# A change to a kernel

A Trainium2 kernel in raw Bass. Each change is traced through the code before it is run; then its result is given, and at the end why.

## The inputs

From the reference program:

~~~python
kernel_name = 'mk_adj_ffn_d1_adj_r2_c212f1'
_drawn_inputs = setup_inputs
def setup_inputs(seed: int=0):
    np.random.seed(seed)
    _w = jnp.asarray
    def _rec_inputs():
        import jax
        import jax.numpy as jnp
        _gk = jax.random.key(seed)
        x = -0.0005207 + 1.001 * jax.random.normal(jax.random.fold_in(_gk, 1), (16, 512, 128), jnp.float32)
        _a = jax.random.bernoulli(jax.random.fold_in(_gk, 2), 0.00390625, (16, 512, 512))
        _a = jnp.logical_or(_a, jnp.swapaxes(_a, -1, -2))
        _a = jnp.logical_or(_a, jnp.eye(512, dtype=bool))
        adj = _a.astype(jnp.int32)
        return (x, adj)
    x, adj = _rec_inputs()
    def _L0_gnn_setup():
        import jax, jax.numpy as jnp
        import numpy as np
        B, N, F_IN, F_OUT, H = (8, 512, 128, 128, 4)
        HD = F_OUT // H
        NEG_SLOPE = 0.2
        key = jax.random.key(seed)
        k1, k2, k3 = jax.random.split(key, 3)
        x = jax.random.normal(k1, (B, N, F_IN), dtype=jnp.float32)
        adj = jnp.ones((B, N, N), dtype=jnp.int32)
        W = jax.random.normal(k2, (F_IN, F_OUT), dtype=jnp.float32) / np.sqrt(F_IN)
        a = jax.random.normal(k3, (H, 2 * HD), dtype=jnp.float32) * np.sqrt(2.0 / (H + 2 * HD))
        return {'x': x, 'adj': adj, 'W': W, 'a': a}
    _L0_gnn_all = _L0_gnn_setup()
    _L0_gnn_in = {k: v for k, v in _L0_gnn_all.items() if k in ('W', 'a')}
    del _L0_gnn_all
    def _L0_ffn_setup():
        import jax, jax.numpy as jnp
        import numpy as np
        B, S, D, H, E, K = (8, 4096, 128, 512, 8, 2)
        key = jax.random.key(seed)
        ks = jax.random.split(key, 7)
        s_in = 1.0 / np.sqrt(D)
        s_hid = 1.0 / np.sqrt(H)
        return {'x': jax.random.normal(ks[0], (B, S, D), dtype=jnp.float32), 'Wg': jax.random.uniform(ks[1], (E, D), jnp.float32, -s_in, s_in), 'bg': jax.random.uniform(ks[2], (E,), jnp.float32, -s_in, s_in), 'W1': jax.random.uniform(ks[3], (E, H, D), jnp.float32, -s_in, s_in), 'b1': jax.random.uniform(ks[4], (E, H), jnp.float32, -s_in, s_in), 'W2': jax.random.uniform(ks[5], (E, D, H), jnp.float32, -s_hid, s_hid), 'b2': jax.random.uniform(ks[6], (E, D), jnp.float32, -s_hid, s_hid)}
    _L0_ffn_all = _L0_ffn_setup()
    _L0_ffn_in = {k: v for k, v in _L0_ffn_all.items() if k in ('Wg', 'bg', 'W1', 'b1', 'W2', 'b2')}
    del _L0_ffn_all
    return {'x': x, 'adj': adj, 'L0_gnn_W': _L0_gnn_in['W'], 'L0_gnn_a': _L0_gnn_in['a'], 'L0_ffn_Wg': _L0_ffn_in['Wg'], 'L0_ffn_bg': _L0_ffn_in['bg'], 'L0_ffn_W1': _L0_ffn_in['W1'], 'L0_ffn_b1': _L0_ffn_in['b1'], 'L0_ffn_W2': _L0_ffn_in['W2'], 'L0_ffn_b2': _L0_ffn_in['b2']}
def setup_inputs(seed=0):
    import zlib
    import numpy as np
    out = dict(_drawn_inputs(seed))
    spreads = {}
    factors = {'L0_ffn_b1': 4.41, 'L0_ffn_b2': 3.514}
    for name, (base, spread) in spreads.items():
        noise = np.random.default_rng([zlib.crc32(name.encode()), seed]).standard_normal(out[name].shape)
        drawn = base * np.exp(spread * noise) if base else spread * noise
        out[name] = jnp.asarray(drawn.astype(out[name].dtype))
    for name, factor in factors.items():
        out[name] = (out[name] * factor).astype(out[name].dtype)
    return out
~~~

## The kernel

This version passes the check below. Parts that the changes do not touch are left out, as marked.

~~~python
from contextlib import ExitStack
import concourse.bass as bass
from concourse import mybir
ALU = mybir.AluOpType
ACT = mybir.ActivationFunctionType
AX = mybir.AxisListType
F32 = mybir.dt.float32
BF16 = mybir.dt.bfloat16
FP16 = mybir.dt.float16
I32 = mybir.dt.int32
U16 = mybir.dt.uint16
U8 = mybir.dt.uint8
FP8 = mybir.dt.float8e4
P = 128
NB = 16
N = 512
D = 128
NT = N // P
H = 4
HD = D // H
E = 8
HID = 512
NC = HID // P
TOK = NB * N
TILES = TOK // P
EPS = 1e-5
# ... lines 27 to 29 left out
BLK = 256
# ... lines 31 to 35 left out
ROW = D + 2
XSCALE = 1024.0
C_ID, C_TRI, C_SEL, C_MASK, C_REV, C_BASE, C_TOK, C_IOTA, C_HALF, C_ONE = range(10)
# ... lines 39 to 49 left out
        for part in range(3):
# ... lines 51 to 59 left out
class Batch:
    def __init__(self, base, i=None, unroll=2):
        self.p, self.q, self.o = base % 2, base % 4, base % 8
        if i is None:
            self.n, self.h, self.f = base, base // 2, base // 4
        else:
            self.n, self.h = i * unroll + base, i * (unroll // 2) + base // 2
            self.f = i * (unroll // 4) + base // 4
def ge(eng, sem, value):
    if isinstance(value, int) and value <= 0:
        return
    eng.wait_ge(sem, value)
def hold(eng, sem, value, turns):
    if isinstance(value, int) and value <= 0:
# ... lines 74 to 79 stand in the diff
    def did(self, ins):
        self.k += 1
        ins.then_inc(self.sem, 1)
    def now(self):
        return self.n * self.per + self.k
    def wait(self):
        self.eng.wait_ge(self.sem, self.now())
    def after(self, k):
        self.eng.wait_ge(self.sem, self.n * self.per + k)
# ... lines 89 to 94 stand in the diff
        def sb(name, shape, dt=F32):
            return ctx.enter_context(nc.sbuf_tensor(name, shape, dt))
        def ps(name, shape, dt=F32):
            return ctx.enter_context(nc.psum_tensor(name, shape, dt))
        def sem(name):
# ... lines 100 to 103 left out
        def C(k, rows=P):
            return cst[0:rows, _O[k]:_O[k] + _W[k]]
        ident = C(C_ID)
# ... lines 107 to 111 left out
        xr = sb("xr", [P, TILES, D])
# ... lines 113 to 122 stand in the diff
        s2c = sb("s2c", [P, 2, NT, H])
        rows = sb("rows", [P, 2, N], BF16)
# ... lines 125 to 135 left out
        att = sb("att", [P, NT, D])
# ... lines 137 to 140 left out
        xn2 = sb("xn2", [P, NT, D])
# ... lines 142 to 153 left out
        PR = sb("PR", [P, 2, TILES])
# ... lines 155 to 159 left out
        rowt = sb("rowt", [P, 2, NT, ROW])
        Wr = sb("Wr", [P, D])
        WT = sb("WT", [P, D])
        acol = sb("acol", [P, 2])
        Am = sb("Am", [P, 2 * H])
        Wa = sb("Wa", [P, 2 * H])
# ... lines 166 to 177 stand in the diff
            .rearrange("p (a g t n w) -> p a g t n w", a=2, g=PAIRS, t=NT, w=2)
        G8 = G[:, 0].rearrange("p h t n -> p (h t n)").bitcast(FP8) \
            .rearrange("p (a g t n w) -> p a g t n w", a=2, g=PAIRS, t=NT, w=2)
# ... lines 181 to 197 stand in the diff
        bidx = sb("bidx", [P, 8, BT], I32)
        yin = adji[:, :, :, :].rearrange("p a t n -> p (a t n)").bitcast(F32) \
            .rearrange("p (b t k d) -> p b t k d", b=4, k=2, d=D)
        bank = [ps(f"bank{k}", [P, 512]) for k in range(8)]
        zb = [bank[0], bank[1], bank[0], bank[1]]
        Ob = [bank[2], bank[3]]
        TR = bank[4]
# ... lines 205 to 218 left out
        Up = [[bank[0], bank[1]], [bank[2], bank[3]]]
        XTp = [bank[4][:, :].bitcast(FP16)[:, 0:2 * BLK].rearrange("p (q n) -> p q n", q=2),
# ... lines 221 to 229 stand in the diff
            ln2 rstd2 nb2_ready xn2_ready x2T_ready xn2T_ready gate_ready route_steps dm_ready place_steps ed_ready rank_ready
            hi_ready lo_ready scattered0 scattered1 tab_steps ends_ready tab_ready pads_ready
            ld_rows0 ld_rows1 ld_rows2 ld_rows3 bt_ready xt_ready up_ready hid_ready split_steps down_ready y_ready
            bidx_ready back0 back1 back2 back3 ld_y0 ld_y1 ld_y2 ld_y3 first_ready second_ready final_ready stored0 stored1 stored2 stored3 pool_turns dve_turns pe_turns"""
        S = {n: sem(n) for n in names.split()}
# ... lines 235 to 240 left out
        xd = x.rearrange("b (t p) d -> p (b t) d", p=P)
# ... lines 242 to 259 stand in the diff
        def steps(eng, body):
            for s in range(-3, BLOCKS):
                body(lambda k, s=s: Batch(s + k) if 0 <= s + k < BLOCKS else None)
        def pad_rows(eng, experts):
            eng.wait_ge(S["ends_ready"], 1)
            for e in experts:
                r = eng.value_load(cnti[0:1, 0, e:e + 1], min_val=e * CAP, max_val=e * CAP + TOK)
                eng.dma_start(xs[bass.ds(r, BLK), :].rearrange("(t p) w -> p t w", p=P), padrow[:, :, :]) \
                   .then_inc(S["pads_ready"], 16)
# ... lines 269 to 296 stand in the diff
            sp.wait_ge(S["tab_ready"], 1)
            sp.wait_ge(S["pads_ready"], 16 * (E + 1))
            sp.wait_ge(scattered[0], 16 * 2 * NT * NB // 2)
            sp.wait_ge(scattered[1], 16 * 2 * NT * NB // 2)
# ... lines 301 to 317 left out
            for k in range(4):
                sp.wait_ge(stored[k], 16 * 4)
        @block.gpsimd
        def _(pool):
            def rstd(name, mv, rs, B, ready, scale=1.0):
                hold(pool, ready, B.n * LN_STEPS + LN_STEPS, S["pool_turns"])
                c = Chain(pool, S[name], 2, B.n)
                c.did(pool.tensor_scalar(rs[:, :], mv[:, :, 1], scale ** -2, EPS * scale ** -2,
# ... lines 326 to 335 stand in the diff
                rstd("rstd2", mv2, rs2, Q, S["ln2"], XSCALE)
# ... lines 337 to 343 left out
            def scatter(Z, j):
# ... lines 345 to 347 left out
                for k in range(2):
                    pool.indirect_dma_start(
                        xs, bass.IndirectOffsetOnAxis(ap=idx[:, Z.p, k, j:j + 1], axis=0),
                        rowt[:, Z.p, j, :], None).then_inc(scattered[Z.p], 16)
            def low_rows(Q):
                hold(pool, S["hi_ready"], Q.n + 1, S["pool_turns"])
                pool.tensor_tensor(rowt[:, Q.p, :, D // 2:D].bitcast(FP16), xn2[:, :, :],
                                   rowt[:, Q.p, :, 0:D // 2].bitcast(FP16), ALU.subtract) \
                    .then_inc(S["lo_ready"], 1)
            def add(R, half):
                hold(pool, S["att_steps"], R.n * ATT_STEPS + 2 * half + 2, S["pool_turns"])
# ... lines 359 to 389 stand in the diff
                for t in range(BT):
                    pool.indirect_dma_start(
                        ybuf, bass.IndirectOffsetOnAxis(ap=bidx[:, B.o, t:t + 1], axis=0),
                        ysb[:, B.q, t, :], None, bounds_check=2 * TOK - 1, oob_is_err=False) \
                        .then_inc(back[B.q], 16)
# ... lines 395 to 406 stand in the diff
                    ge(act, S["o_ready"], (M.n - 1) * NT)
                if k % NT == 0:
                    act.wait_ge(S["z_ready"], M.n * H + h + 1)
# ... lines 410 to 423 stand in the diff
                ge(act, S["lo_ready"], Q.n)
                normalise(xn2, xr[:, bass.ds(Q.n * NT, NT), :], rs2, nb2, S["xn2_ready"])
            def copy_xT(F):
                act.wait_ge(S["xT_ready"], F.n + 1)
                ge(act, S["h_ready"], F.n)
                act.activation(xnT[:, :], TR[:, :], ACT.Copy).then_inc(S["xnT_ready"], 1)
# ... lines 430 to 450 left out
            def body(at):
                p1, p0, m2, m3, m4 = at(1), at(0), at(-2), at(-3), at(-4)
                if p1:
                    normalised(p1)
                if m4:
                    weights(m4)
                if p0:
                    sign(p0, 0)
                    exponentials(p0)
                if m3:
                    copy_x2T(m3)
                    high_rows(m3)
                if p0:
                    sign(p0, 2)
                if p1:
                    copy_xT(p1)
                if p0:
                    sign(p0, 4)
                    sign(p0, 6)
                    sign(p0, 8)
                    sign(p0, 10)
                    sign(p0, 12)
                if p1:
                    copy_rows(p1)
                if p0:
# ... lines 476 to 482 stand in the diff
                    act.wait_ge(S["bt_ready"], X.n + 1)
                    ge(act, S["up_ready"], (X.n - 1) * NC)
                    act.activation(xt[:, X.p], XTp[X.p], ACT.Copy).then_inc(S["xt_ready"], 1)
# ... lines 486 to 497 left out
            def first(n, q, k):
                act.wait_ge(ld_y[k], q * 16 + 16)
                for j in range(NT):
                    act.activation(yin[:, k, j, 0, :], yin[:, k, j, 0, :], ACT.Copy,
                                   scale=PR[:, 0, bass.ds(n * NT + j, 1)]).then_inc(S["first_ready"], 1)
# ... lines 503 to 512 left out
                    store(q * 4 + k - 1, (k - 1) % 4)
# ... lines 514 to 519 stand in the diff
                dve.tensor_copy(dst[:, :], src).then_inc(S["const_ready"], 1)
            dve.memset(rows[:, :, :], 0.0).then_inc(S["const_ready"], 1)
            dve.tensor_copy(carry[:, :], C(C_BASE)).then_inc(S["const_ready"], 1)
            dve.memset(padrow[:, :, 0:D], 0.0).then_inc(S["const_ready"], 1)
# ... lines 524 to 584 stand in the diff
                dve.scalar_tensor_tensor(nb[:, :], mv[:, :, 0], -1.0, rs[:, :], ALU.mult, ALU.mult).then_inc(nb_ready, 1)
# ... lines 586 to 603 left out
            def residual(R, half):
                ts = slice(2 * half, 2 * half + 2)
# ... lines 606 to 608 left out
            def attention(R, half):
                c = Chain(dve, S["att_steps"], ATT_STEPS, R.n)
                c.k = 2 * half
                ts = slice(2 * half, 2 * half + 2)
                dve.wait_ge(S["sum_ready"], R.n * 2 + half + 1)
                ge(dve, S["x1_ready"], R.n * 2 + half - 1)
                c.did(dve.reciprocal(rec[:, ts, :], T[:, ts, :, 0, HD]))
                c.wait()
# ... lines 617 to 632 stand in the diff
                hold(dve, S["x1_ready"], R.n * 2 + half + 1, S["dve_turns"])
# ... lines 634 to 641 stand in the diff
                st = Chain(dve, S["s_steps"], S_STEPS, F.n)
                dve.wait_ge(S["h_ready"], F.n + 1)
# ... lines 644 to 751 left out
            def indices(Z):
                pc = Chain(dve, S["place_steps"], PLACE_STEPS, Z.n)
                pc.k = 9
# ... lines 755 to 761 stand in the diff
                    route(m4, 8)
                if m3:
                    shift2(m3)
                if m2:
# ... lines 766 to 773 stand in the diff
                    difference(m4)
# ... lines 775 to 801 left out
                if m1:
# ... lines 803 to 816 stand in the diff
                    edges(p0)
                if m3:
                    route(m3, 2)
                if p0:
# ... lines 821 to 826 stand in the diff
                    route(m3, 4)
# ... lines 828 to 835 left out
                if p0:
# ... lines 837 to 844 stand in the diff
                t.did(ins)
# ... lines 846 to 851 stand in the diff
            step(dve.tensor_copy(cnt[:, 1, :], cnti[:, 1, :]))
            cur = 1
            for d in (1, 2, 4):
# ... lines 855 to 860 stand in the diff
            step(dve.tensor_reduce(tf[:, 0, :], cube[:, :, :], AX.X, ALU.add))
# ... lines 862 to 866 left out
            step(dve.tensor_scalar(tab[:, 0, :], tf[:, 4, :], float(E * CAP), None, ALU.min))
# ... lines 868 to 873 stand in the diff
                c = Chain(dve, S["split_steps"], 2, U.n)
                c.did(dve.tensor_copy(hp[:, U.q, 0], h32[:, U.p]))
                c.wait()
                c.did(dve.tensor_tensor(hp[:, U.q, 1], h32[:, U.p], hp[:, U.q, 0], ALU.subtract))
            def work(at):
                U, Y = at(2), at(0)
# ... lines 880 to 893 left out
            def second(n, q, k):
# ... lines 895 to 902 left out
                dve.tensor_tensor(yk[:, :, 1, :], yk[:, :, 1, :], yk[:, :, 0, :], ALU.add).then_inc(S["final_ready"], 1)
# ... lines 904 to 907 left out
# ... lines 908 to 934 stand in the diff
# ... lines 935 to 977 left out
            def gate(Q):
                pe.wait_ge(S["xn2T_ready"], Q.n + 1)
                for j in range(NT):
                    last = mm(gp[:, j, :], xn2T[:, j * P:(j + 1) * P], WgT[:, :], start=True, stop=True)
# ... lines 982 to 992 left out
            def ranks(Z):
# ... lines 994 to 998 left out
                for j in range(NT):
                    last = mm(totp, onesb[:, :], sel[:, j, :], start=(j == 0), stop=(j == NT - 1),
                              skip_group_check=True)
# ... lines 1002 to 1007 stand in the diff
                        pe.wait_ge(S["xnT_ready"], m1.n + 1)
# ... lines 1009 to 1075 left out
                    broadcast(p0, 1)
# ... lines 1077 to 1083 stand in the diff
            def layers(at):
                X, U, Y = at(3), at(2), at(0)
                if X:
                    pe.wait_ge(ld_rows[X.q], X.f * 16 + 16)
                    ge(pe, S["xt_ready"], X.n - 1)
                    xv = xb[:, X.q, :, 0:D].bitcast(FP16).rearrange("p t (q d) -> p t q d", q=2)
                    for q in range(2):
                        for t in range(BT):
                            last = pe.transpose(XTp[X.p][:, q, t * P:(t + 1) * P], xv[:, t, q, :], identh[:, :])
# ... lines 1093 to 1098 stand in the diff
                        o = Up[U.p][c // 2][:, (c % 2) * BLK:(c % 2 + 1) * BLK]
                        for n, (wq, xq) in enumerate(((0, 0), (0, 1), (1, 0))):
                            w = W1h[:, wq, bass.ds(ex, 1), c * P:(c + 1) * P].rearrange("p e h -> p (e h)")
                            last = mm(o, w, xt[:, U.p, xq, :], start=(n == 0), stop=(n == 2))
# ... lines 1103 to 1108 stand in the diff
                        w = [W2h[:, q, bass.ds(ey, 1), c, :].rearrange("p e d -> p (e d)") for q in range(2)]
                        for n, (hq, wq) in enumerate(((0, 0), (1, 0), (0, 1))):
                            for t in range(BT):
                                last = mm(Yp[Y.p][:, t, :], hp[:, Y.q, hq, c, t * P:(t + 1) * P], w[wq],
                                          start=(c == 0 and n == 0 and t == 0),
                                          stop=(c == NC - 1 and n == 2), skip_group_check=True)
                    last.then_inc(S["down_ready"], 1)
# ... lines 1116 to 1118 left out
def kernel(**inputs):
# ... lines 1120 to 1124 left out
    for name in _INS:
# ... lines 1126 to 1131 stand in the diff
    arrays["in_const"] = constants(np)
# ... lines 1133 to 1137 left out
~~~

## The check

Each version is built for the chip and then run in the instruction-level simulator with its race detector on. The run must end, and the outputs must be finite and agree with the reference within bounds. A version can fail by a data race, a semaphore race, a deadlock, NaN or inf, wrong values, a read of memory that it has not written, or a refusal by the build. The simulator fills memory that was never written with NaN and refuses most reads of bytes that still belong to an earlier tile.

## Change 1, to the kernel above

~~~diff
--- before.py
+++ after.py
@@ -74,6 +74,8 @@
         return
     eng.wait_ge(sem, value)
     eng.sem_inc(turns, 1)
+def tail(B):
+    return isinstance(B.n, int) and B.n >= TAIL
 class Chain:
     def __init__(self, eng, sem, per, n):
         self.eng, self.sem, self.per, self.n, self.k = eng, sem, per, n, 0
@@ -89,6 +91,11 @@
 SIGNS = H * NT
 PAIRS = H // 2
 EDGE = 0x8181
+GROUPS = [(0, 1), (1, 1)] + [(b, 2) for b in range(2, NB, 2)]
+LN1_DONE = [2 * NT * sum(n for _, n in GROUPS[:g + 1]) for g in range(len(GROUPS))]
+TAIL = NB - 2
+SCALE1, SCALE2 = 12, 17
+PIECES = 4
 LN_STEPS, S_STEPS, MX_STEPS, ARG_STEPS, X_STEPS, ATT_STEPS, ROUTE_STEPS, PLACE_STEPS = 8, 5, 2, 6, 2, 4, 13, 10
 def build(nc, x, adj, W, a, Wg, bg, W1, b1, W2, b2, const, out):
     with ExitStack() as ctx:
@@ -113,10 +120,10 @@
         adji = sb("adji", [P, 2, NT, N], I32)
         edge = sb("edge", [P, 2, NT, N], U16)
         G = sb("G", [P, 2, H, NT, N], BF16)
-        mv1 = sb("mv1", [P, NT, 2])
-        bs1 = sb("bs1", [P, NT, 6])
-        rs1 = sb("rs1", [P, NT])
-        nb1 = sb("nb1", [P, NT])
+        mv1 = sb("mv1", [P, TILES, 2])
+        bs1 = sb("bs1", [P, TILES, 6])
+        rs1 = sb("rs1", [P, TILES])
+        nb1 = sb("nb1", [P, TILES])
         xn = sb("xn", [P, NT, D])
         xnT = sb("xnT", [P, N])
         s3 = sb("s3", [P, NT, 3, 8])
@@ -166,12 +173,13 @@
         Wgr = sb("Wgr", [E, D])
         WgT = sb("WgT", [P, E])
         bgb = sb("bgb", [P, E])
-        b1r = sb("b1r", [E * NC, P])
+        b1r = sb("b1r", [P, E * NC])
         b1s = sb("b1s", [P, E * NC])
         b2b = sb("b2b", [P, E, D])
         W1h = sb("W1h", [P, 2, E, HID], FP16)
         W2h = sb("W2h", [P, 2, E, NC, D], FP16)
         sc = sb("sc", [P, 16])
+        top = sb("top", [P, 4])
         Gw = G[:, 0].rearrange("p h t n -> p (h t n)").bitcast(U16) \
             .rearrange("p (a g t n) -> p a g t n", a=2, g=PAIRS, t=NT)
         Gs = G[:, 0].rearrange("p h t n -> p (h t n)").bitcast(U8) \
@@ -181,17 +189,19 @@
         edge8 = edge[:, :, :, :].rearrange("p a t n -> p (a t n)").bitcast(FP8) \
             .rearrange("p (a t n w) -> p a t n w", a=2, t=NT, w=2)[:, :, :, :, 0]
         Gf = G[:, :, :, :, :].rearrange("p a h t n -> p (a h t n)").bitcast(F32)
-        W1r = Gf[:, 0:E * NC * D].rearrange("p (t d) -> p t d", d=D)
-        W2r = Gf[:, E * NC * D:2 * E * NC * D].rearrange("p (e h) -> p e h", h=HID)
+        W2r = Gf[:, 0:E * NC * D]
+        W1r = Gf[:, E * NC * D:2 * E * NC * D]
+        W1f = W1h[:, :, :, :].rearrange("p q e h -> p q (e h)")
+        W2f = W2h[:, :, :, :, :].rearrange("p q e c d -> p q (e c d)")
         tf = sb("tf", [P, 8, TAB])
         cube = sb("cube", [P, TAB, E])
         cnt = sb("cnt", [P, 6, E])
         cnti = sb("cnti", [P, 2, E], I32)
         tab = sb("tab", [P, 2, TAB], I32)
         padrow = sb("padrow", [P, BT, ROW])
-        h32 = Gf[:, 0:2 * NC * BLK].rearrange("p (a c n) -> p a c n", a=2, c=NC)
-        hp = G[:, :, :, :, :].rearrange("p a h t n -> p (a h t n)")[:, 4 * NC * BLK:12 * NC * BLK] \
-            .bitcast(FP16).rearrange("p (a q c n) -> p a q c n", a=4, q=2, c=NC)
+        h32 = sb("h32", [P, 2, NC, BLK])
+        hp = G[:, 1].rearrange("p h t n -> p (h t n)").bitcast(FP16) \
+            .rearrange("p (a q c n) -> p a q c n", a=4, q=2, c=NC)
         xb = sb("xb", [P, 4, BT, ROW])
         xt = sb("xt", [P, 2, 2, BLK], FP16)
         ysb = sb("ysb", [P, 4, BT, D])
@@ -221,9 +231,9 @@
                bank[5][:, :].bitcast(FP16)[:, 0:2 * BLK].rearrange("p (q n) -> p q n", q=2)]
         Yp = [bank[6][:, 0:BT * D].rearrange("p (t d) -> p t d", d=D),
               bank[7][:, 0:BT * D].rearrange("p (t d) -> p t d", d=D)]
-        names = """ld_const ld_small ld_w1 ld_w2 ld_x0 ld_x1 ld_adj0 ld_adj1
-            const_ready prep_step prep_pe prep_act w_pe w_act w_dve scale_ready small_ready
-            ln1 rstd1 nb1_ready xn_ready xT_ready xnT_ready h_ready s_steps sT_ready rows_ready mx_steps S_ready
+        names = """ld_const ld_small ld_w1 ld_w2 ld_x0 ld_x1 ld_x2 ld_adj0 ld_adj1
+            const_ready prep_step prep_pe w_max w_rows w_top w_all scale_steps w_act w_dve small_ready
+            ln1 var1_ready rstd1_ready nb1_ready xn_ready xT_ready xnT_ready h_ready s_steps sT_ready rows_ready mx_steps S_ready
             arg_steps exp_ready v_steps rest_ready part3_ready
             edge_ready z_ready z_used g_ready
             o_ready t_steps sum_ready att_steps x1_ready
@@ -242,18 +252,24 @@
         outd = out.rearrange("b (t p) d -> p (b t) d", p=P)
         adjd = adj.rearrange("b (t p) n -> b p t n", p=P)
         yd = ybuf.rearrange("(t p k) d -> p t k d", k=2, p=P)
-        XSPLIT = 3 * NT
-        SMALL = 8
         def slots(eng, body, ahead, behind):
             start = behind + 3
             pairs = (NB - ahead - start) // 2
+            def fixed(s):
+                at = lambda k: Batch(s + k) if 0 <= s + k < NB else None
+                at.s = s
+                return at
+            def looped(u, i):
+                at = lambda k: Batch(start + u + k, i)
+                at.s = None
+                return at
             for s in range(-ahead, start):
-                body(lambda k, s=s: Batch(s + k) if 0 <= s + k < NB else None)
+                body(fixed(s))
             with eng.Fori(0, pairs) as i:
                 for u in range(2):
-                    body(lambda k, u=u: Batch(start + u + k, i))
+                    body(looped(u, i))
             for s in range(start + 2 * pairs, NB + behind):
-                body(lambda k, s=s: Batch(s + k) if 0 <= s + k < NB else None)
+                body(fixed(s))
         def blocks(eng, body):
             for n in range(BLOCKS):
                 body(Batch(n))
@@ -269,28 +285,25 @@
         block = ctx.enter_context(nc.Block())
         @block.sync
         def _(sp):
+            sp.dma_start(xr[:, 0:NT, :], xd[:, 0:NT, :]).then_inc(S["ld_x0"], 16)
             sp.dma_start(cst[:, :], const).then_inc(S["ld_const"], 16)
             sp.dma_start(Wr[:, :], W).then_inc(S["ld_small"], 16)
-            for k in range(2):
-                for h in range(H):
-                    lo = HD * (1 - k)
-                    sp.dma_start(acol[HD * h:HD * (h + 1), k:k + 1],
-                                 a[h:h + 1, lo:lo + HD].rearrange("h d -> d h")).then_inc(S["ld_small"], 16)
             sp.dma_start(Wgr[:, :], Wg).then_inc(S["ld_small"], 16)
-            sp.dma_start(b1r[:, :], b1.rearrange("e (c p) -> (e c) p", p=P)).then_inc(S["ld_small"], 16)
-            sp.dma_start(W1r, W1.rearrange("e (c p) d -> p (e c) d", p=P)).then_inc(S["ld_w1"], 16)
-            sp.dma_start(W2r, W2.rearrange("e d h -> d e h")).then_inc(S["ld_w2"], 16)
-            sp.dma_start(xr[:, 0:XSPLIT, :], xd[:, 0:XSPLIT, :]).then_inc(S["ld_x0"], 16)
             def load_adj(B):
                 ge(sp, S["edge_ready"], B.n - 1)
                 sp.dma_start(adji[:, B.p], adjd[bass.ds(B.n, 1)].rearrange("b p t n -> p (b t) n")) \
                   .then_inc(ld_adj[B.p], 16)
+            sp.dma_start(xr[:, NT:4 * NT, :], xd[:, NT:4 * NT, :]).then_inc(S["ld_x1"], 16)
             load_adj(Batch(0))
+            sp.dma_start(xr[:, 4 * NT:TILES, :], xd[:, 4 * NT:TILES, :]).then_inc(S["ld_x2"], 16)
             load_adj(Batch(1))
-            sp.dma_start(xr[:, XSPLIT:TILES, :], xd[:, XSPLIT:TILES, :]).then_inc(S["ld_x1"], 16)
+            sp.dma_start(b1r[:, :], b1.rearrange("p e c -> p (e c)")).then_inc(S["ld_w1"], 16)
+            sp.dma_start(W1r, W1.rearrange("d e h -> d (e h)")).then_inc(S["ld_w1"], 16)
             with sp.Fori(0, (NB - 2) // 2) as i:
                 load_adj(Batch(2, i))
                 load_adj(Batch(3, i))
+            sp.wait_ge(S["o_ready"], NB * NT)
+            sp.dma_start(W2r, W2.rearrange("p e c d -> p (e c d)")).then_inc(S["ld_w2"], 16)
             pad_rows(sp, range(E // 2))
             sp.dma_start(xs[E * CAP:E * CAP + BLK, :].rearrange("(t p) w -> p t w", p=P), padrow[:, :, :]) \
               .then_inc(S["pads_ready"], 16)
@@ -326,10 +339,16 @@
                                          ALU.mult, ALU.add))
                 hold(pool, S[name], c.now(), S["pool_turns"])
                 c.did(pool.tensor_tensor(rs[:, :], rs[:, :], C(C_HALF), ALU.pow))
-            def rstd1(L):
-                hold(pool, S["xn_ready"], L.n * NT, S["pool_turns"])
-                hold(pool, S["nb1_ready"], L.n, S["pool_turns"])
-                rstd("rstd1", mv1, rs1, L, S["ln1"])
+            def rstd1(g):
+                b, n = GROUPS[g]
+                r = rs1[:, b * NT:(b + n) * NT]
+                half = C(C_HALF).unsqueeze(1).to_broadcast([P, n, NT])
+                hold(pool, S["ln1"], LN1_DONE[g], S["pool_turns"])
+                pool.tensor_scalar(r, mv1[:, b * NT:(b + n) * NT, 1], 1.0, EPS, ALU.mult, ALU.add) \
+                    .then_inc(S["var1_ready"], 1)
+                hold(pool, S["var1_ready"], g + 1, S["pool_turns"])
+                r = r.rearrange("p (a t) -> p a t", t=NT)
+                pool.tensor_tensor(r, r, half, ALU.pow).then_inc(S["rstd1_ready"], 1)
             def rstd2(Q):
                 hold(pool, S["xn2_ready"], Q.n * NT, S["pool_turns"])
                 hold(pool, S["nb2_ready"], Q.n, S["pool_turns"])
@@ -359,31 +378,33 @@
                 xh = xr[:, bass.ds(R.n * NT + 2 * half, 2), :]
                 pool.tensor_tensor(xh, xh, att[:, 2 * half:2 * half + 2, :], ALU.add).then_inc(S["x1_ready"], 1)
             def body(at):
-                p2, p0, m1, m2, m3, m4 = at(2), at(0), at(-1), at(-2), at(-3), at(-4)
+                p0, m1, m2, m3, m4 = at(0), at(-1), at(-2), at(-3), at(-4)
                 if p0:
                     low_part(p0)
                 if m4:
                     scatter(m4, 0)
-                if p2:
-                    rstd1(p2)
-                if m3:
+                if at.s is not None and at.s + 3 < len(GROUPS):
+                    rstd1(at.s + 3)
+                if m3 and not tail(m3):
                     low_rows(m3)
                 if m2:
                     rstd2(m2)
                 if m4:
                     scatter(m4, 1)
-                if m1:
+                if m1 and not tail(m1):
                     add(m1, 0)
                 if m4:
                     scatter(m4, 2)
                     scatter(m4, 3)
-                if m1:
+                if m1 and not tail(m1):
                     add(m1, 1)
             hold(pool, S["ld_const"], 16, S["pool_turns"])
             pool.dma_start(b2b[:, :, :].rearrange("p e d -> p (e d)"),
                            b2.rearrange("e d -> (e d)").partition_broadcast(P)).then_inc(S["small_ready"], 16)
             pool.dma_start(bgb[:, :], bg.partition_broadcast(P)).then_inc(S["small_ready"], 16)
-            slots(pool, body, 2, 4)
+            for g in range(3):
+                rstd1(g)
+            slots(pool, body, 0, 4)
             def send(B):
                 hold(pool, S["bidx_ready"], B.n + 1, S["pool_turns"])
                 hold(pool, S["y_ready"], B.n + 1, S["pool_turns"])
@@ -395,12 +416,17 @@
             blocks(pool, send)
         @block.scalar
         def _(act):
-            act.wait_ge(S["scale_ready"], 1)
-            for u in range(2 * E):
-                act.wait_ge(S["w_pe"], u + 1)
-                dst = W1h[:, 0, u, :] if u < E else W2h[:, 0, u - E, :, :].rearrange("p c d -> p (c d)")
-                act.activation(dst, bank[u % 4][:, :], ACT.Copy,
-                               scale=sc[:, 3:4] if u < E else sc[:, 7:8]).then_inc(S["w_act"], 1)
+            for k in range(2):
+                for h in range(H):
+                    lo = HD * (1 - k)
+                    act.dma_start(acol[HD * h:HD * (h + 1), k:k + 1],
+                                  a[h:h + 1, lo:lo + HD].rearrange("h d -> d h")).then_inc(S["ld_small"], 16)
+            def high_weights(raw, split, scale, step):
+                act.wait_ge(S["scale_steps"], step)
+                w = E * HID // PIECES
+                for k in range(PIECES):
+                    act.activation(split[:, 0, k * w:(k + 1) * w], raw[:, k * w:(k + 1) * w], ACT.Copy,
+                                   scale=scale).then_inc(S["w_act"], 1)
             def sign(M, k):
                 h = k // NT
                 if k == 0:
@@ -410,14 +436,15 @@
                 for mt in (k % NT, k % NT + 1):
                     act.activation(Gs[:, M.p, h // 2, mt, :, h % 2], zb[h][:, :], ACT.Sign,
                                    bias=s2c[:, M.p, mt, h:h + 1]).then_inc(S["z_used"], 1)
-            def normalise(dst, src, rs, nb, ready):
+            def normalise(dst, src, rs, nb, ready, first=0):
                 for j in range(NT):
-                    act.activation(dst[:, j, :], src[:, j, :], ACT.Identity, bias=nb[:, j:j + 1],
-                                   scale=rs[:, j:j + 1]).then_inc(ready, 1)
+                    act.activation(dst[:, j, :], src[:, j, :], ACT.Identity, bias=nb[:, bass.ds(first + j, 1)],
+                                   scale=rs[:, bass.ds(first + j, 1)]).then_inc(ready, 1)
             def normalised(L):
-                act.wait_ge(S["nb1_ready"], L.n + 1)
+                known = isinstance(L.n, int) and L.n < NB // 2
+                act.wait_ge(S["nb1_ready"], (L.n + 1 if L.n < 2 else L.n // 2 + 2) if known else len(GROUPS))
                 ge(act, S["xT_ready"], L.n)
-                normalise(xn, xr[:, bass.ds(L.n * NT, NT), :], rs1, nb1, S["xn_ready"])
+                normalise(xn, xr[:, bass.ds(L.n * NT, NT), :], rs1, nb1, S["xn_ready"], L.n * NT)
             def normalised2(Q):
                 act.wait_ge(S["nb2_ready"], Q.n + 1)
                 ge(act, S["x2T_ready"], Q.n)
@@ -476,7 +503,10 @@
                     sign(p0, 14)
                 if m2:
                     normalised2(m2)
+                if at.s == NB + 1:
+                    high_weights(W1r, W1f, sc[:, 3:4], SCALE1)
             slots(act, body, 1, 4)
+            high_weights(W2r, W2f, sc[:, 7:8], SCALE2)
             def hidden(at):
                 X, U = at(3), at(2)
                 if X:
@@ -514,6 +544,19 @@
             store(15, 3)
         @block.vector
         def _(dve):
+            def stats(c, src, bs, mv, js):
+                for j in js:
+                    c.did(dve.bn_stats(bs[:, j, :], src[:, j, :]))
+                hold(dve, c.sem, c.now(), S["dve_turns"])
+                for j in js:
+                    c.did(dve.bn_aggr(mv[:, j, :], bs[:, j, :]))
+            def group_stats(g):
+                b, n = GROUPS[g]
+                dve.wait_ge(S["ld_x0" if b == 0 else "ld_x1" if b < 4 else "ld_x2"], 16)
+                for l in range(b, b + n):
+                    c = Chain(dve, S["ln1"], LN_STEPS, l)
+                    stats(c, xr, bs1, mv1, range(l * NT, (l + 1) * NT))
+            group_stats(0)
             dve.wait_ge(S["ld_const"], 16)
             for dst, src in ((identb, ident), (identh, ident), (trib, C(C_TRI)), (onesb, C(C_ONE)),
                              (selb, C(C_SEL))):
@@ -524,61 +567,63 @@
             dve.memset(padrow[:, :, D:D + 1], float(2 * TOK)).then_inc(S["const_ready"], 1)
             dve.memset(padrow[:, :, D + 1:D + 2], 0.0).then_inc(S["const_ready"], 1)
             dve.wait_ge(S["const_ready"], 10)
-            dve.wait_ge(S["ld_small"], 16 * (2 * H + 3))
+            dve.wait_ge(S["ld_small"], 16 * (2 * H + 2))
             k = Chain(dve, S["prep_step"], 0, 0)
             k.did(dve.tensor_scalar(Am[:, 0:H], C(C_MASK), acol[:, 0:1], None, ALU.mult))
             k.did(dve.tensor_scalar(Am[:, H:2 * H], C(C_MASK), acol[:, 1:2], None, ALU.mult))
             dve.wait_ge(S["prep_pe"], 1)
             k.did(dve.tensor_copy(WT[:, :], bank[4][:, 0:D]))
             k.did(dve.tensor_scalar(WgT[:, :], bank[5][:, 0:E], 1.0 / XSCALE, None, ALU.mult))
-            k.did(dve.tensor_copy(b1s[:, :], bank[6][:, 0:E * NC]))
             dve.wait_ge(S["prep_pe"], 2)
             k.did(dve.tensor_copy(Wa[:, :], bank[4][:, D:D + 2 * H]))
-            dve.wait_ge(S["ld_w1"], 16)
-            k.did(dve.tensor_reduce(sc[:, 0:1], W1r, AX.XY, ALU.max, apply_absolute_value=True))
-            dve.wait_ge(S["ld_w2"], 16)
-            k.did(dve.tensor_reduce(sc[:, 1:2], W2r, AX.XY, ALU.max, apply_absolute_value=True))
-            k.wait()
-            k.did(dve.tensor_reduce(sc[:, 2:3], b1s[:, :], AX.X, ALU.max, apply_absolute_value=True))
-            dve.wait_ge(S["prep_pe"], 3)
-            k.did(dve.tensor_reduce(tf[0:1, 0, 0:1], bank[5][0:1, 128:256], AX.X, ALU.max))
-            k.did(dve.tensor_reduce(tf[0:1, 0, 1:2], bank[5][0:1, 256:384], AX.X, ALU.max))
-            k.did(dve.tensor_reduce(tf[0:1, 0, 2:3], bank[5][0:1, 384:512], AX.X, ALU.max))
-            dve.wait_ge(S["prep_pe"], 4)
-            k.did(dve.tensor_scalar(sc[:, 0:1], bank[4][:, 256:257], 1e-20, None, ALU.max))
-            k.did(dve.tensor_scalar(sc[:, 1:2], bank[4][:, 257:258], 1e-20, None, ALU.max))
-            k.wait()
-            k.did(dve.scalar_tensor_tensor(sc[:, 2:3], sc[:, 0:1], 128.0, bank[4][:, 258:259], ALU.mult, ALU.add))
-            k.wait()
-            k.did(dve.tensor_scalar(sc[:, 4:7].bitcast(I32), sc[:, 0:3].bitcast(I32), 0x7F800000, None,
-                                    ALU.bitwise_and))
-            k.wait()
-            k.did(dve.reciprocal(sc[:, 12:15], sc[:, 4:7]))
-            k.wait()
-            k.did(dve.tensor_scalar(sc[:, 3:4], sc[:, 12:13], 2.0 ** 13, None, ALU.mult))
-            k.did(dve.tensor_scalar(sc[:, 7:8], sc[:, 13:14], 2.0 ** 13, None, ALU.mult))
-            k.did(dve.tensor_scalar(sc[:, 8:9], sc[:, 14:15], 2.0 ** 13, None, ALU.mult))
-            k.did(dve.tensor_scalar(sc[:, 9:10], sc[:, 4:5], 2.0 ** -13 / XSCALE, None, ALU.mult))
-            k.did(dve.tensor_scalar(sc[:, 11:12], sc[:, 6:7], 2.0 ** -13, None, ALU.mult))
-            k.did(dve.tensor_scalar(sc[:, 15:16], sc[:, 5:6], 2.0 ** -13, None, ALU.mult))
-            k.wait()
-            k.did(dve.tensor_tensor(sc[:, 10:11], sc[:, 9:10], sc[:, 8:9], ALU.mult))
-            k.did(dve.tensor_tensor(sc[:, 11:12], sc[:, 11:12], sc[:, 15:16], ALU.mult))
-            k.did(dve.tensor_scalar(b1s[:, :], b1s[:, :], sc[:, 8:9], None, ALU.mult))
-            k.wait()
-            dve.sem_inc(S["scale_ready"], 1)
-            for u in range(2 * E):
-                dve.wait_ge(S["w_act"], u + 1)
-                part = [(W1h[:, q, u, :] if u < E else W2h[:, q, u - E, :, :].rearrange("p c d -> p (c d)"))
-                        for q in range(2)]
-                dve.scalar_tensor_tensor(part[1], bank[u % 4][:, :], sc[:, 3:4] if u < E else sc[:, 7:8],
-                                         part[0], ALU.mult, ALU.subtract).then_inc(S["w_dve"], 1)
-            def stats(c, src, bs, mv, js):
-                for j in js:
-                    c.did(dve.bn_stats(bs[:, j, :], src[:, j, :]))
-                hold(dve, c.sem, c.now(), S["dve_turns"])
-                for j in js:
-                    c.did(dve.bn_aggr(mv[:, j, :], bs[:, j, :]))
+            k = Chain(dve, S["scale_steps"], 0, 0)
+            def largest_weights(W, q):
+                dve.tensor_reduce(sc[:, q:q + 1], W, AX.X, ALU.max, apply_absolute_value=True).then_inc(S["w_max"], 1)
+            def top_rows(columns, rows, first):
+                dve.wait_ge(S["w_rows"], rows)
+                for r, q in enumerate(columns):
+                    dve.tensor_reduce(top[0:1, q:q + 1], bank[5][0:1, r * P:(r + 1) * P], AX.X, ALU.max) \
+                       .then_inc(S["w_top"], 1)
+            def exponent(q):
+                k.did(dve.tensor_scalar(sc[:, 4 + q:5 + q].bitcast(I32), sc[:, q:q + 1].bitcast(I32), 0x7F800000,
+                                        None, ALU.bitwise_and))
+            def scales1():
+                dve.wait_ge(S["w_all"], 1)
+                k.did(dve.tensor_scalar(sc[:, 0:1], bank[5][:, 2 * P:2 * P + 1], 1e-20, None, ALU.max))
+                k.wait()
+                k.did(dve.scalar_tensor_tensor(sc[:, 2:3], sc[:, 0:1], 128.0, bank[5][:, 2 * P + 2:2 * P + 3],
+                                               ALU.mult, ALU.add))
+                exponent(0)
+                k.wait()
+                exponent(2)
+                k.wait()
+                k.did(dve.reciprocal(sc[:, 12:13], sc[:, 4:5]))
+                k.did(dve.reciprocal(sc[:, 14:15], sc[:, 6:7]))
+                k.wait()
+                k.did(dve.tensor_scalar(sc[:, 3:4], sc[:, 12:13], 2.0 ** 13, None, ALU.mult))
+                k.did(dve.tensor_scalar(sc[:, 8:9], sc[:, 14:15], 2.0 ** 13, None, ALU.mult))
+                k.did(dve.tensor_scalar(sc[:, 9:10], sc[:, 4:5], 2.0 ** -13 / XSCALE, None, ALU.mult))
+                k.did(dve.tensor_scalar(sc[:, 11:12], sc[:, 6:7], 2.0 ** -13, None, ALU.mult))
+                k.wait()
+                k.did(dve.tensor_tensor(sc[:, 10:11], sc[:, 9:10], sc[:, 8:9], ALU.mult))
+                k.did(dve.tensor_scalar(b1s[:, :], b1r[:, :], sc[:, 8:9], None, ALU.mult))
+            def scales2():
+                dve.wait_ge(S["w_all"], 2)
+                k.did(dve.tensor_scalar(sc[:, 1:2], bank[5][:, 2 * P + 1:2 * P + 2], 1e-20, None, ALU.max))
+                k.wait()
+                exponent(1)
+                k.wait()
+                k.did(dve.reciprocal(sc[:, 13:14], sc[:, 5:6]))
+                k.did(dve.scalar_tensor_tensor(sc[:, 11:12], sc[:, 5:6], 2.0 ** -13, sc[:, 11:12], ALU.mult, ALU.mult))
+                k.wait()
+                k.did(dve.tensor_scalar(sc[:, 7:8], sc[:, 13:14], 2.0 ** 13, None, ALU.mult))
+            def low_weights(raw, split, scale, done):
+                w = E * HID // PIECES
+                for p in range(PIECES):
+                    dve.wait_ge(S["w_act"], done + p + 1)
+                    dve.scalar_tensor_tensor(split[:, 1, p * w:(p + 1) * w], raw[:, p * w:(p + 1) * w], scale,
+                                             split[:, 0, p * w:(p + 1) * w], ALU.mult, ALU.subtract) \
+                       .then_inc(S["w_dve"], 1)
             def shift(nb, mv, rs, rstd_ready, nb_ready, used, B):
                 dve.wait_ge(rstd_ready, B.n * 2 + 2)
                 ge(dve, used, B.n * NT)
@@ -617,16 +662,14 @@
                 c.did(dve.tensor_tensor(
                     att[:, ts, :].rearrange("p t (h d) -> p t h d", d=HD), T[:, ts, :, 0, 0:HD],
                     rec[:, ts, :].unsqueeze(3).to_broadcast([P, 2, H, HD]), ALU.mult))
-            def stats1(L, js):
-                if isinstance(L.n, int):
-                    dve.wait_ge(S["ld_x0"], 16)
-                    if L.n * NT >= XSPLIT:
-                        dve.wait_ge(S["ld_x1"], 16)
-                c = Chain(dve, S["ln1"], LN_STEPS, L.n)
-                c.k = 2 * js[0]
-                if js[0] == 0:
-                    hold(dve, S["nb1_ready"], L.n, S["dve_turns"])
-                stats(c, xr[:, bass.ds(L.n * NT, NT), :], bs1, mv1, js)
+                if tail(R):
+                    c.wait()
+                    xh = xr[:, R.n * NT + 2 * half:R.n * NT + 2 * half + 2, :]
+                    dve.tensor_tensor(xh, xh, att[:, ts, :], ALU.add).then_inc(S["x1_ready"], 1)
+            def low_rows(Q):
+                dve.wait_ge(S["hi_ready"], Q.n + 1)
+                dve.tensor_tensor(rowt[:, Q.p, :, D // 2:D].bitcast(FP16), xn2[:, :, :],
+                                  rowt[:, Q.p, :, 0:D // 2].bitcast(FP16), ALU.subtract).then_inc(S["lo_ready"], 1)
             def stats2(R, half):
                 c = Chain(dve, S["ln2"], LN_STEPS, R.n)
                 c.k = 4 * half
@@ -634,8 +677,12 @@
                 if half == 0:
                     hold(dve, S["nb2_ready"], R.n, S["dve_turns"])
                 stats(c, xr[:, bass.ds(R.n * NT, NT), :], bs2, mv2, [2 * half, 2 * half + 1])
-            def shift1(L):
-                shift(nb1, mv1, rs1, S["rstd1"], S["nb1_ready"], S["xn_ready"], L)
+            def shift1(g):
+                b, n = GROUPS[g]
+                t = slice(b * NT, (b + n) * NT)
+                dve.wait_ge(S["rstd1_ready"], g + 1)
+                dve.scalar_tensor_tensor(nb1[:, t], mv1[:, t, 0], -1.0, rs1[:, t], ALU.mult, ALU.mult) \
+                   .then_inc(S["nb1_ready"], 1)
             def shift2(Q):
                 shift(nb2, mv2, rs2, S["rstd2"], S["nb2_ready"], S["xn2_ready"], Q)
             def scores(F):
@@ -755,7 +802,14 @@
                 pc.after(7)
                 pc.did(dve.tensor_copy(idx[:, Z.p], slotf[:, :, :]))
             def body(at):
-                p2, p1, p0, m1, m2, m3, m4 = at(2), at(1), at(0), at(-1), at(-2), at(-3), at(-4)
+                p1, p0, m1, m2, m3, m4 = at(1), at(0), at(-1), at(-2), at(-3), at(-4)
+                if at.s == 0:
+                    dve.wait_ge(S["small_ready"], 32)
+                if at.s == NB + 1:
+                    scales1()
+                if at.s == NB + 3:
+                    dve.wait_ge(S["ld_w2"], 16)
+                    largest_weights(W2r, 1)
                 if m2:
                     residual(m2, 0)
                 if m4:
@@ -766,8 +820,15 @@
                     attention(m2, 0)
                 if m4:
                     route(m4, 9)
-                if p1:
-                    shift1(p1)
+                if at.s == -1:
+                    group_stats(1)
+                    shift1(0)
+                    group_stats(2)
+                if at.s == 0:
+                    shift1(1)
+                    shift1(2)
+                if at.s is not None and 0 < at.s <= len(GROUPS) - 3:
+                    shift1(at.s + 2)
                 if p0:
                     largest(p0)
                 if m4:
@@ -803,14 +864,12 @@
                     scaled_sums(m1, 0)
                 if m4:
                     indices(m4)
-                if p2:
-                    stats1(p2, [0, 1])
+                if at.s is not None and 0 <= at.s and at.s + 3 < len(GROUPS):
+                    group_stats(at.s + 3)
                 if m2:
                     stats2(m2, 0)
                 if m3:
                     route(m3, 0)
-                if p2:
-                    stats1(p2, [2, 3])
                 if m3:
                     route(m3, 1)
                 if p0:
@@ -821,6 +880,8 @@
                     third_part(p0)
                 if m3:
                     route(m3, 3)
+                    if tail(m3):
+                        low_rows(m3)
                 if m2:
                     stats2(m2, 1)
                 if m3:
@@ -837,8 +898,15 @@
                     mask(p0, 0)
                 if m3:
                     route(m3, 7)
-            dve.wait_ge(S["small_ready"], 32)
-            slots(dve, body, 2, 4)
+                if at.s == NB - 1:
+                    dve.wait_ge(S["ld_w1"], 32)
+                    largest_weights(W1r, 0)
+                    largest_weights(b1r[:, :], 2)
+                if at.s == NB:
+                    top_rows((0, 2), 1, 0)
+                if at.s == NB + 2:
+                    low_weights(W1r, W1f, sc[:, 3:4], 0)
+            slots(dve, body, 1, 4)
             t = Chain(dve, S["tab_steps"], 0, 0)
             dve.wait_ge(S["place_steps"], NB * PLACE_STEPS)
             def step(ins):
@@ -846,6 +914,7 @@
                 t.wait()
             step(dve.tensor_copy(cnti[:, 0, :], carry[:, :]))
             dve.sem_inc(S["ends_ready"], 1)
+            top_rows((1,), 2, 2)
             step(dve.tensor_tensor(cnt[:, 0, :], carry[:, :], C(C_BASE), ALU.subtract))
             step(dve.tensor_scalar(cnti[:, 1, :], cnt[:, 0, :], float(BLK - 1), None, ALU.add))
             step(dve.tensor_scalar(cnti[:, 1, :], cnti[:, 1, :], BLK.bit_length() - 1, None, ALU.arith_shift_right))
@@ -855,6 +924,7 @@
                 step(dve.tensor_copy(cnt[:, cur + 1, 0:d], cnt[:, cur, 0:d]))
                 step(dve.tensor_tensor(cnt[:, cur + 1, d:E], cnt[:, cur, d:E], cnt[:, cur, 0:E - d], ALU.add))
                 cur += 1
+            scales2()
             ends = cnt[:, cur, :].unsqueeze(1).to_broadcast([P, TAB, E])
             io = C(C_IOTA).unsqueeze(2).to_broadcast([P, TAB, E])
             step(dve.tensor_tensor(cube[:, :, :], io, ends, ALU.is_ge))
@@ -868,6 +938,7 @@
             step(dve.tensor_scalar(tab[:, 1, :], tf[:, 0, :], float(E - 1), None, ALU.min))
             step(dve.tensor_scalar(tf[:, 5, :], tf[:, 0, :], -1.0, float(E), ALU.mult, ALU.add))
             dve.sem_inc(S["tab_ready"], 1)
+            low_weights(W2r, W2f, sc[:, 7:8], PIECES)
             def split(U):
                 dve.wait_ge(S["hid_ready"], U.n * NC + NC)
                 ge(dve, S["down_ready"], U.n - 3)
@@ -908,27 +979,23 @@
         def _(pe):
             mm = pe.matmul
             pe.wait_ge(S["ld_const"], 16)
-            pe.wait_ge(S["ld_small"], 16 * (2 * H + 3))
+            pe.wait_ge(S["ld_small"], 16 * (2 * H + 2))
             pe.transpose(bank[4][:, 0:D], Wr[:, :], ident)
-            pe.transpose(bank[5][:, 0:E], Wgr[:, :], C(C_ID, E)[:, 0:E])
-            pe.transpose(bank[6][:, 0:E * NC], b1r[:, :], C(C_ID, E * NC)[:, 0:E * NC]).then_inc(S["prep_pe"], 1)
+            pe.transpose(bank[5][:, 0:E], Wgr[:, :], C(C_ID, E)[:, 0:E]).then_inc(S["prep_pe"], 1)
+            pe.wait_ge(S["prep_step"], 4)
+            mm(bank[4][:, D:D + 2 * H], WT[:, :], Am[:, :], start=True, stop=True).then_inc(S["prep_pe"], 1)
             pe.wait_ge(S["prep_step"], 5)
-            mm(bank[4][:, D:D + 2 * H], WT[:, :], Am[:, :], start=True, stop=True).then_inc(S["prep_pe"], 1)
-            pe.wait_ge(S["prep_step"], 9)
-            for q in range(3):
-                last = pe.transpose(bank[5][0:1, 128 * (q + 1):128 * (q + 2)], sc[:, q:q + 1], ident)
-            last.then_inc(S["prep_pe"], 1)
-            pe.wait_ge(S["prep_step"], 12)
-            mm(bank[4][:, 256:259], C(C_ONE, 1), tf[0:1, 0, 0:3], start=True, stop=True).then_inc(S["prep_pe"], 1)
-            for u in range(2 * E):
-                ge(pe, S["w_dve"], u - 3)
-                ge(pe, S["w_act"], u - 3)
-                for c in range(NC):
-                    src = W1r[:, u * NC + c, :] if u < E else W2r[:, u - E, c * P:(c + 1) * P]
-                    last = pe.transpose(bank[u % 4][:, c * P:(c + 1) * P], src, ident)
-                last.then_inc(S["w_pe"], 1)
-            pe.wait_ge(S["w_dve"], 2 * E)
             pe.wait_ge(S["const_ready"], 10)
+            def weight_rows(columns, ready):
+                pe.wait_ge(S["w_max"], ready)
+                for r, q in enumerate(columns):
+                    last = pe.transpose(bank[5][0:1, r * P:(r + 1) * P], sc[:, q:q + 1], ident)
+                last.then_inc(S["w_rows"], 1)
+            def weight_tops(columns, ready):
+                pe.wait_ge(S["w_top"], ready)
+                for q in columns:
+                    last = mm(bank[5][:, 2 * P + q:2 * P + q + 1], C(C_ONE, 1), top[0:1, q:q + 1], start=True, stop=True)
+                last.then_inc(S["w_all"], 1)
             def broadcast(M, h):
                 if h == 0:
                     pe.wait_ge(S["rows_ready"], M.n + 1)
@@ -1002,6 +1069,8 @@
                 last.then_inc(S["rank_ready"], 1)
             def body(at):
                 p0, m1, m2, m4, m5 = at(0), at(-1), at(-2), at(-4), at(-5)
+                if at.s == NB + 1:
+                    weight_tops((0, 2), 2)
                 if m4:
                     ge(pe, S["xn2T_ready"], m4.n)
                     if m1:
@@ -1077,7 +1146,11 @@
                 if m1:
                     sums(m1, 0, 2)
                     sums(m1, 0, 3)
+                if at.s == NB:
+                    weight_rows((0, 2), 2)
             slots(pe, body, 0, 5)
+            weight_rows((1,), 3)
+            weight_tops((1,), 3)
             held = [None, None, None]
             def expert(B):
                 return pe.value_load(tab[0:1, 1, bass.ds(B.n, 1)], min_val=0, max_val=E - 1)
@@ -1093,6 +1166,8 @@
                     last.then_inc(S["bt_ready"], 1)
                 ey, ex = held[0], held[2]
                 if U:
+                    if U.n == 0:
+                        pe.wait_ge(S["w_dve"], PIECES)
                     pe.wait_ge(S["xt_ready"], U.n + 1)
                     ge(pe, S["hid_ready"], (U.n - 1) * NC)
                     for c in range(NC):
@@ -1103,6 +1178,8 @@
                         last.then_inc(S["up_ready"], 1)
                 held[:] = held[1:] + [expert(X) if X else None]
                 if Y:
+                    if Y.n == 0:
+                        pe.wait_ge(S["w_dve"], 2 * PIECES)
                     pe.wait_ge(S["split_steps"], Y.n * 2 + 2)
                     ge(pe, S["y_ready"], Y.n - 1)
                     for c in range(NC):
@@ -1126,6 +1203,12 @@
         arr = inputs[name]
         if name == "adj":
             arr = np.transpose(arr, (0, 2, 1))
+        if name == "L0_ffn_W1":
+            arr = np.transpose(arr, (2, 0, 1))
+        if name == "L0_ffn_W2":
+            arr = np.transpose(np.reshape(arr, (E, D, NC, P)), (3, 0, 2, 1))
+        if name == "L0_ffn_b1":
+            arr = np.transpose(np.reshape(arr, (E, NC, P)), (2, 0, 1))
         arr = np.ascontiguousarray(arr)
         arrays[f"in_{name}"] = arr
         args.append(nc.dram_tensor(f"in_{name}", arr.shape, mybir.dt.from_np(arr.dtype), kind="ExternalInput").ap())
~~~

### Trace

1. Diff in order.
 - `tail`, `GROUPS`, `LN1_DONE`, `TAIL=14`, `SCALE1=12`, `SCALE2=17`, `PIECES=4`: constants.
 - `mv1/bs1/rs1/nb1` grow to `TILES` columns; `b1r` becomes [P, 32]; `top` is new.
 - `W2r` moves to `G[:,0]`, `W1r` to `G[:,1]`; `h32` gets its own tensor; `hp` moves to `G[:,1]`.
 - Semaphores: `scale_ready`, `prep_act`, `w_pe`, `rstd1` go; `ld_x2`, `w_max`, `w_rows`, `w_top`, `w_all`, `scale_steps`, `var1_ready`, `rstd1_ready` come.
 - `slots` gives `at.s`, None in the loop. DMAs are reordered; W2 loads after `o_ready`.
 - Pool: `rstd1` by group; tail batches lose `add` and `low_rows`.
 - Scalar: `acol` DMAs, `high_weights`, `normalise` with an offset.
 - Vector: group statistics, `scales1/2`, `largest_weights`, `top_rows`, `low_weights`, tail `add` and `low_rows`.
 - PE: the prep shrinks; `weight_rows` and `weight_tops` use `bank[5]`. Host: W1, W2, b1 are transposed.

2. Layouts. `Gf` holds 8192 floats and E*NC*D = 4096, so `W2r` is exactly `G[:,0]` and `W1r` exactly `G[:,1]`. Host W1 becomes (d, e, h), matching `W1h[d, q, e, h]`. W2 (E, D, NC, P) under (3,0,2,1) gives (p, e, c, d), matching `W2h`. b1 gives (p, e, c), the column order that the removed transpose made. `hp` needs 4*2*4*256 = 8192 half-words, which is `G[:,1]`. The shapes agree. SBUF grows by about 10 KiB and the total cannot be formed from the printed lines.

3. Does the W2 DMA overwrite sign data still in use? The printed `Gw`, `Gs` and `G8` live in `G[:,0]`, and `sp.wait_ge(S["o_ready"], NB * NT)` precedes the load. The signs use `o_ready` at NT per batch as their reuse guard, so 64 means that every batch has been consumed. Closed.

4. Prep counts. `ld_small`: 8 + Wr + Wgr = 10, and 16*(2H+2) = 160. `prep_step`: Am 1 and 2, WT 3, WgT 4, Wa 5; PE waits 4, then 5. `scales1` increments 1, 2, 3, 4, 5-6, 7-10, 11-12, which is 12; `scales2` ends at 17. Both constants agree.

5. Groups. There are nine. Pool does 0-2, then s+3 for s = 0..5. Vector runs `group_stats` 0, 1, 2, then s+3, and `shift1` 0 at s=-1, 1 and 2 at s=0, 3..8 at s=1..6. Scalar needs batch 2 at s=1 with count 3, given at s=0; batch 4 at s=3 with count 4, given at s=1; batch 8 at s=7 with count 9, given at s=6. `LN1_DONE` is 8, 16, 32, up to 128. No cycle here.

6. Two engines now increment `x1_ready`. Can Vector's 29th increment pass Pool's 28th? At s=15 `stats2(m2,1)` with batch 13 holds for 13*2+1+1 = 28, before the s=16 attention of batch 14. For `lo_ready`, `hi_ready >= 15` follows Scalar's `normalised2(14)`, which waited `lo_ready >= 14`. Both are ordered.

7. Fixed slots. Vector, ahead 1 and behind 4: start 7, four pairs, the loop covers 7..14, fixed 15..19. PE, behind 5: start 8, the loop covers 8..15, fixed 16..20. Scalar is like Vector. Every tested `at.s` is therefore a fixed slot, and the tail batches fall there.

8. Now the weight handshake. Vector ends s=15 with `w_max` at 2. PE ends s=16 with `weight_rows((0, 2), 2)`, making `w_rows` 1. Vector has `if at.s == NB: top_rows((0, 2), 1, 0)` as the last lines of body s=16, after `route(m3, 7)`; that makes `w_top` 2. PE runs `if at.s == NB + 1: weight_tops((0, 2), 2)` as the first lines of body s=17. The question is whether Vector can reach the end of s=16 without anything from PE s=17.

9. PE's slot labels need aligning with the others. PE's body names p0, m1, m2, m4, m5 and has no at(1), so it transposes batch s for `xT` no earlier than PE slot s, while Scalar does `copy_xT(p1)` for batch s at its slot s-1. PE slot s thus begins alongside Scalar and Vector slot s-1. The second transpose fits: PE's m4 branch waits `ge(pe, S["xn2T_ready"], m4.n)`, the reuse guard before batch m4 is transposed, and Scalar's `copy_x2T(m3)` takes that same batch at slot s-1.

10. Put in numbers. PE s=17 has m4 = 13. The transposes of `xn2` for batch 13 come after `weight_tops` in that body. Scalar s=16 runs `copy_x2T(m3)` with m3 = 13 and must wait for them. `gate(13)` has `pe.wait_ge(S["xn2T_ready"], Q.n + 1)` = 14, which that Scalar copy supplies, so `gate(13)` lies in PE s=17 or later.

11. Vector s=16 has m3 = 13 and issues `route(m3, 0)` up to `route(m3, 7)` before `top_rows`. The body of `route` is left out, but routing batch 13 works from the gate's logits, and `gate_ready` sits directly before `route_steps` in the name list. Some step of 0..7 then waits for `gate(13)`. The Vector queue is strict FIFO, as the Trainium skill's PSUM page has it, so `top_rows` cannot go ahead of that wait.

12. The cycle: PE s=17 waits for `w_top >= 2`; `w_top` comes from Vector's last lines of s=16; Vector stops earlier in `route` for `gate(13)`; `gate(13)` stands behind the PE wait. PE cannot skip it either: TensorE's reorder window only pulls weight loads ahead of matmuls, by its skill page, and does not carry a matmul past a semaphore wait. Could another increment satisfy `w_top`? Only `top_rows` increments it, and the second call comes after the slots. Nothing breaks the cycle.

13. Remaining places. `scales1` at Vector s=17 and `high_weights` at Scalar s=17 lie behind the same stall. `weight_rows((1,), 3)` comes after PE's slots, when Vector's s=19 has set `w_max` to 3, and its `top_rows((1,), 2, 2)` follows the slots, so that later handshake has no such cycle. Whether `bank[5]` is idle at slots 16 and 17 depends on left-out lines.

14. Weighing. Layouts, counts, group order and shared semaphores close. The PE and Vector cycle is met on every schedule if `route` steps 0 to 7 read the gate logits, which the slot alignment supports. It precedes any possible value error. The forecast is a hang at PE slot 17, with the unseen `route` body as the remaining doubt.

Verdict before the run: it deadlocks (chance of passing: 14 in 100).

### Result

The version deadlocked.

~~~text
DeadlockException: Deadlock detected!
simulate(): machine quiescent with 13 timeline(s) still parked — deadlock:
  Core 0: DVE waits for PE, PE waits for DVE.
  The program has branches, so an instruction said to be still to come may never run.
  Core 0: DVE is stuck at I-8365 (EventSemaphore, just before kernel.py:647): o_ready (Sem142) is 60 and must be >= 61. PE I-13964 (Matmult, kernel.py:1024) would add 1, but comes 19 instructions after I-13943, where PE is stuck; 3 more instructions would add to it.
  Core 0: PE is stuck at I-13943 (Matmult, kernel.py:997): w_top (Sem114) is 0 and must be >= 2. DVE I-8406 (TensorReduce, kernel.py:585) would add 1, but comes 25 instructions after I-8365, where DVE is stuck; 2 more instructions would add to it.
  Core 0: PL is stuck at I-1853 (EventSemaphore, just before kernel.py:368): place_steps (Sem156) is 129 and must be >= 130. DVE I-8368 (TensorCopy, kernel.py:803) would add 1, but comes 2 instructions after I-8365, where DVE is stuck; 30 more instructions would add to it.
  Core 0: SP is stuck at I-90 (DMACopy, kernel.py:306): o_ready (Sem142) is 60 and must be >= 64. PE I-13964 (Matmult, kernel.py:1024) would add 1, but comes 19 instructions after I-13943, where PE is stuck; 3 more instructions would add to it.
  Core 0: ACT is stuck at I-3404 (EventSemaphore, just before kernel.py:460): x2T_ready (Sem151) is 13 and must be >= 14. PE I-13950 (Matmult, kernel.py:1036) would add 1, but comes 6 instructions after I-13943, where PE is stuck; 2 more instruc
~~~

## Trying a fix

Step 12 found this cycle. PE holds at `w_top` 0, needing 2; DVE at `o_ready` 60, needing 61. That increment is 19 instructions beyond PE's wait. PE must finish slot 17 first, and `scales1` must follow DVE slot 17's work. The final ACT line is cut.

~~~diff
--- before.py
+++ after.py
@@ -806,6 +806,4 @@
                 if at.s == 0:
                     dve.wait_ge(S["small_ready"], 32)
-                if at.s == NB + 1:
-                    scales1()
                 if at.s == NB + 3:
                     dve.wait_ge(S["ld_w2"], 16)
@@ -905,4 +903,6 @@
                 if at.s == NB:
                     top_rows((0, 2), 1, 0)
+                if at.s == NB + 1:
+                    scales1()
                 if at.s == NB + 2:
                     low_weights(W1r, W1f, sc[:, 3:4], 0)
@@ -1070,6 +1070,4 @@
             def body(at):
                 p0, m1, m2, m4, m5 = at(0), at(-1), at(-2), at(-4), at(-5)
-                if at.s == NB + 1:
-                    weight_tops((0, 2), 2)
                 if m4:
                     ge(pe, S["xn2T_ready"], m4.n)
@@ -1149,4 +1147,6 @@
                 if at.s == NB:
                     weight_rows((0, 2), 2)
+                if at.s == NB + 1:
+                    weight_tops((0, 2), 2)
             slots(pe, body, 0, 5)
             weight_rows((1,), 3)
~~~

PE can now supply Vector slot 16 before it asks for `w_top`, and Vector finishes slot 17 before it asks for `w_all`. Scalar asks for the scales at the end of its slot 17, and Vector needs the first weight pieces only at the end of slot 18. No count or space changes. The remaining risk is a left-out use of `bank[5]` in slot 17 or 18, or a race that the hang hid; passing is likely. Chance of passing: 66 in 100.

The patched version passed the check.

The pass confirms that the cycle was the fault, and moving `weight_tops` behind PE's slot 17 work, together with `scales1` behind Vector's slot 17 work, cures it. The patched version was not run on a chip. "PE must finish slot 17 first" is too strong: PE need only issue what Vector's slot 16 waits for. That `scales1` "must follow" Vector's slot 17 work guesses at left-out lines; no run tested it alone.

## Why change 1 failed

A wait in an in-order queue holds back all that the queue has yet to issue, so the awaited increment may not depend on any of it. The waits are real semaphores, and Vector instructions and matmuls keep program order, so a chip would hang too: the Trainium skill's debugging page lists an unsatisfiable set of semaphore waits as a cause. Before the change, the weight handshake ran ahead of the slots, where no increment in it depended on slot work.

The trace in hindsight. The forecast was right. Steps 8 and 12 decided it: PE waits for `w_top` at the head of slot 17, and Vector increments it at the tail of slot 16. The cycle's other edge was misplaced.

Step 12 is false in "Vector stops earlier in `route` for `gate(13)`": Vector stops at the `o_ready` wait, before the last step of `indices(12)` and so before `route(m3, 0)`. Step 11 rested on the left-out body of `route` and on name order; the result neither needs nor tests it. Step 10's alignment of PE slot 17 with Scalar slot 16 is borne out by Scalar's wait for `x2T_ready`.

Step 13 left `bank[5]` to unseen lines; the patched version passed the check with that bank used at the end of slot 17.

To carry over. When a change adds a wait on another engine to a software pipeline, align the slot numbers of the two queues, then list what the waiting engine has yet to issue behind that wait and check that the other engine needs none of it, directly or through a third engine, before its increment.
